# A change to a kernel

A Trainium2 kernel in raw Bass for eight cores. Each change is traced through the code before it is run; then its result is given, and at the end why.

## The inputs

From the reference program:

~~~python
kernel_name = 'mk_seq_preln_d1_jaxref_2048_2ab35a'
def setup_inputs(seed: int = 0):
    np.random.seed(seed)
    _w = jnp.asarray
    def _L0_attn_setup():
        import jax, jax.numpy as jnp
        import numpy as np
        D_MODEL = 2048
        N_QUERY = 4
        N_HEAD = 8
        D_HEAD = D_MODEL // (N_QUERY * N_HEAD)
        D_KV = D_HEAD * N_HEAD
        BATCH, SEQ = (2, 2048)
        key = jax.random.key(seed)
        ks = jax.random.split(key, 5)
        w_scale = 1.0 / np.sqrt(D_MODEL).astype(np.float32)
        x = jax.random.normal(ks[0], (BATCH, SEQ, D_MODEL), jnp.float32)
        Wq = jax.random.normal(ks[1], (D_MODEL, D_MODEL), jnp.float32) * w_scale
        Wk = jax.random.normal(ks[2], (D_KV, D_MODEL), jnp.float32) * w_scale
        Wv = jax.random.normal(ks[3], (D_KV, D_MODEL), jnp.float32) * w_scale
        memory = jax.random.normal(ks[4], (D_KV, D_KV), jnp.float32) * 0.02
        memory_norm = jnp.ones((D_KV, 1), jnp.float32)
        memory_weight = jnp.ones((1,), jnp.float32)
        return dict(x=x, Wq=Wq, Wk=Wk, Wv=Wv, memory=memory, memory_norm=memory_norm, memory_weight=memory_weight)
    _L0_attn_in = _L0_attn_setup()
    def _L0_ffn_setup():
        import jax, jax.numpy as jnp
        import numpy as np
        HIDDEN = 2048
        INTER = 8192
        B, S = (4, 1024)
        def _qmatmul(x, w_int8, scale):
            y = jnp.einsum('bsh,ho->bso', x, w_int8.astype(x.dtype))
            return y * scale
        key = jax.random.key(seed)
        ks = jax.random.split(key, 7)
        x = jax.random.normal(ks[0], (B, S, HIDDEN), dtype=jnp.float32)
        w_gate = jax.random.randint(ks[1], (HIDDEN, INTER), -128, 128, dtype=jnp.int32).astype(jnp.int8)
        w_up = jax.random.randint(ks[2], (HIDDEN, INTER), -128, 128, dtype=jnp.int32).astype(jnp.int8)
        w_down = jax.random.randint(ks[3], (INTER, HIDDEN), -128, 128, dtype=jnp.int32).astype(jnp.int8)
        s_gate = jax.random.uniform(ks[4], (INTER,), dtype=jnp.float32) * 0.02 + 0.001
        s_up = jax.random.uniform(ks[5], (INTER,), dtype=jnp.float32) * 0.02 + 0.001
        s_down = jax.random.uniform(ks[6], (HIDDEN,), dtype=jnp.float32) * 0.02 + 0.001
        return {'x': x, 'w_gate': w_gate, 'w_up': w_up, 'w_down': w_down, 's_gate': s_gate, 's_up': s_up, 's_down': s_down}
    _L0_ffn_in = _L0_ffn_setup()
    _d = {
        "L0_attn_x": _L0_attn_in["x"],
        "L0_attn_Wq": _L0_attn_in["Wq"],
        "L0_attn_Wk": _L0_attn_in["Wk"],
        "L0_attn_Wv": _L0_attn_in["Wv"],
        "L0_attn_memory": _L0_attn_in["memory"],
        "L0_attn_memory_norm": _L0_attn_in["memory_norm"],
        "L0_attn_memory_weight": _L0_attn_in["memory_weight"],
        "L0_ffn_w_gate": _L0_ffn_in["w_gate"],
        "L0_ffn_w_up": _L0_ffn_in["w_up"],
        "L0_ffn_w_down": _L0_ffn_in["w_down"],
        "L0_ffn_s_gate": _L0_ffn_in["s_gate"],
        "L0_ffn_s_up": _L0_ffn_in["s_up"],
        "L0_ffn_s_down": _L0_ffn_in["s_down"],
    }
    _x0 = _d["L0_attn_x"]
    _d["L0_attn_x"] = jax.random.normal(jax.random.fold_in(jax.random.key(seed), 1), (4, 2048, 2048), dtype=_x0.dtype)
    del _x0
    return _d
~~~

## The kernel

This version passes the check below.

~~~python
import contextlib
import numpy as np
import ml_dtypes
import concourse.bass as bass
import concourse.mybir as mybir
from concourse.bass_utils import run_bass_kernel_spmd
F32 = mybir.dt.float32
BF16 = mybir.dt.bfloat16
I8 = mybir.dt.int8
I32 = mybir.dt.int32
AF = mybir.ActivationFunctionType
ALU = mybir.AluOpType
AX = mybir.AxisListType
BF = ml_dtypes.bfloat16
D = 2048
INTER = 8192
EPS = 1e-5
RD = 1.0 / 2048.0
HALF_EXP = 0x1FBD1DF5
BOUND = -1.05 / 8.0
SEM_NAMES = (
    "const", "wv", "wk", "memw", "xs0", "xs1", "xs2", "x1a", "x1b", "out",
    "ring0", "ring1", "ring2", "ring3",
    "bn", "sqrt", "apply", "tr", "trev", "kv", "kvfree", "ksq", "qsq", "vinit", "wcol", "csu",
    "fdone", "ffree", "bias", "sc", "ex", "av", "avfree", "num", "rcp", "pt", "padd", "stat",
    "emin", "eexp", "sigma", "tm", "var2", "sqrt2", "ln2", "th", "fuse", "y", "dve", "pool", "accz",
)
MEM_AT = {6: (0, 0), 9: (0, 1), 12: (0, 2), 15: (0, 3), 22: (1, 0), 25: (1, 1), 28: (1, 2), 31: (1, 3)}
ELU_AT = {p - 1: m for p, m in MEM_AT.items()}
STAT_AT = {7: (0, 0), 10: (0, 1), 13: (0, 2), 16: (0, 3), 23: (1, 0), 26: (1, 1), 29: (1, 2)}
LS_AT = 17
LN2_AT = (18, 19, 20)
V_LS = 24
V_LN = 28
def group_size(key):
    return {"q": 16, "g": 16, "u": 16, "d": 16, "md": 4, "mf": 4}.get(key[0], 1)
def pair_groups(P):
    b, i2 = divmod(P, 16)
    j = i2 + 2
    m = MEM_AT.get(P)
    md = [("md",) + m] if m else []
    mf = [("mf",) + m + (fc,) for fc in range(4)] if m else []
    if b == 0 and j < 16:
        return ([("qn", j - 1, 1)] + md + [("q", j, 0)] + mf[0:2] + [("q", j, 1)] + mf[2:4] + [("qn", j, 0)])
    if P == 14:
        return [("qn", 15, 1)]
    if P == LS_AT:
        return [("ls", 0, 0), ("ls", 0, 1)]
    return md + mf
def ffn_groups(b):
    out = []
    for qt in range(4):
        for it in range(16):
            out += [("g", b, qt, it), ("u", b, qt, it)]
        out += [("d", b, qt, dch) for dch in range(16)]
    return out
PRO_KN = [("kn", m) for m in range(10)]
POST = [("q", 0, 0), ("kn", 10), ("q", 0, 1), ("kn", 11), ("kn", 12), ("qn", 0, 0), ("q", 1, 0), ("kn", 13),
        ("kn", 14), ("kn", 15), ("q", 1, 1), ("qn", 0, 1), ("qn", 1, 0)]
PAIRS = [pair_groups(P) for P in range(32)]
FFN = [ffn_groups(0), ffn_groups(1)]
FFN_ORDER = FFN[0][:V_LS] + [("ls", 1, 0), ("ls", 1, 1)] + FFN[0][V_LS:] + FFN[1]
ORDER = PRO_KN + POST + [g for p in PAIRS for g in p] + FFN_ORDER
GI = {g: i for i, g in enumerate(ORDER)}
FV = {g: v for v, g in enumerate(FFN[0] + FFN[1])}
QI = {(j, b): 2 * j + b for j in range(16) for b in range(2)}
MI = {m: i for i, m in enumerate(MEM_AT.values())}
def steps_of(groups):
    parts = [(g, c) for g in groups for c in range(group_size(g))]
    n = len(parts)
    return [parts[k * n // 16:(k + 1) * n // 16] for k in range(16)]
FILL = [steps_of(p) for p in PAIRS]
DONE = [[g for g, c in FILL[P][k] if c == group_size(g) - 1] for P in range(32) for k in range(16)]
def av_step(kt):
    return {11: 14, 12: 15, 13: 15, 14: 16, 15: 17}.get(kt, kt + 4)
AV_AT = {}
for _P in range(32):
    for _kt in range(16):
        AV_AT.setdefault(16 * _P + av_step(_kt), []).append((_P, _kt))
KV = []
for _i in range(16):
    KV.append(("v", _i))
    if _i % 4 == 3:
        KV += [("k", _i // 4, kc) for kc in range(4)]
KVI = {g: i for i, g in enumerate(KV)}
def unit_of(key):
    return key[1] if key[0] == "q" else 16 + FV[key]
def slot_of(unit):
    return (unit + 2) % 4
def freed_by(unit):
    return ("q", unit, 1) if unit < 16 else (FFN[0] + FFN[1])[unit - 16]
def build_nc():
    nc = bass.Bass("TRN2", target_bir_lowering=False)
    x_d = nc.dram_tensor("x", [2048, D], F32, kind="ExternalInput").ap()
    xt_d = nc.dram_tensor("xt", [16, 128, 1024], F32, kind="ExternalInput").ap()
    wqt_d = nc.dram_tensor("wqt", [16, 128, 2048], F32, kind="ExternalInput").ap()
    wkt_d = nc.dram_tensor("wkt", [4, 128, 2048], F32, kind="ExternalInput").ap()
    wvt_d = nc.dram_tensor("wvt", [128, 8192], F32, kind="ExternalInput").ap()
    mem_d = nc.dram_tensor("memi", [128, 2048], F32, kind="ExternalInput").ap()
    mnorm_d = nc.dram_tensor("mnorm", [128, 512], F32, kind="ExternalInput").ap()
    mw_d = nc.dram_tensor("mw", [128, 1], F32, kind="ExternalInput").ap()
    wf_d = nc.dram_tensor("wf8", [192, 128, 2048], I8, kind="ExternalInput").ap()
    sg_d = nc.dram_tensor("sg", [128, 64], F32, kind="ExternalInput").ap()
    su_d = nc.dram_tensor("su", [128, 64], F32, kind="ExternalInput").ap()
    sd_d = nc.dram_tensor("sd", [128, 16], F32, kind="ExternalInput").ap()
    eyeb_d = nc.dram_tensor("eyeb", [128, 128], BF16, kind="ExternalInput").ap()
    blk_d = nc.dram_tensor("blk", [128, 128], BF16, kind="ExternalInput").ap()
    ones_d = nc.dram_tensor("ones", [128, 128], F32, kind="ExternalInput").ap()
    yt_d = nc.dram_tensor("yt", [16, 128, 1024], F32, kind="ExternalOutput").ap()
    with contextlib.ExitStack() as es:
        def sbt(n, shp, dt):
            return es.enter_context(nc.sbuf_tensor(n, shp, dt))
        def pst(n):
            return es.enter_context(nc.psum_tensor(n, [128, 512], F32))
        eyeb = sbt("eyeb_s", [128, 128], BF16)
        blk = sbt("blk_s", [128, 128], BF16)
        ones = sbt("ones_s", [128, 128], F32)
        mem_s = sbt("mem_s", [128, 4, 512], BF16)
        mnorm = sbt("mnorm_s", [128, 4, 128], BF16)
        mw_s = sbt("mw_s", [128, 1], F32)
        wcol = sbt("wcol", [128, 2], F32)
        epsc = sbt("epsc", [128, 1], F32)
        sg_s = sbt("sg_s", [128, 64], F32)
        su_s = sbt("su_s", [128, 64], F32)
        sd_s = sbt("sd_s", [128, 16], F32)
        bias_s = sbt("bias_s", [128, 64], F32)
        kmq = sbt("kmq", [128, 16], F32)
        kmax = sbt("kmax", [128, 4], F32)
        qm = sbt("qm", [128, 1], F32)
        bnd = sbt("bnd", [128, 1], F32)
        bst = sbt("bst", [128, 2, 24], F32)
        stat = sbt("stat", [128, 2, 8], F32)
        k_fm = sbt("k_fm", [128, 4, 2048], BF16)
        v_tm = sbt("v_tm", [128, 16, 4, 192], BF16)
        q0 = sbt("q0", [128, 16, 512], BF16)
        q1 = sbt("q1", [128, 16, 512], BF16)
        x1a = sbt("x1a", [128, 16, 512], F32)
        x1b = sbt("x1b", [128, 16, 512], F32)
        fused = sbt("fused", [128, 16, 512], BF16)
        ring = sbt("ring", [128, 4, 2048], BF16)
        et = sbt("et", [128, 10, 512], BF16)
        sigma = sbt("sigma", [128, 4, 512], BF16)
        sqb = sbt("sqb", [128, 2, 512], BF16)
        num = sbt("num", [128, 512], BF16)
        den = sbt("den", [128, 512], F32)
        rm = sbt("rm", [128, 512], F32)
        tm = sbt("tm", [128, 2, 512], F32)
        pt = sbt("pt", [128, 512], F32)
        acc = sbt("acc", [128, 2, 512], F32)
        sbank = [pst("ps%d" % i) for i in range(4)]
        avb = [pst("pav0"), pst("pav1")]
        fbank = [pst("pf0"), pst("pf1")]
        tbank = [avb[h][:].bitcast(BF16) for h in range(2)]
        S = {k: es.enter_context(nc.semaphore("s_" + k)) for k in SEM_NAMES}
        qs = [q0, q1]
        x1s = [x1a, x1b]
        lnown = x1b[:].bitcast(BF16).rearrange("p a (h t) -> p (a h) t", h=2)
        lnoth = x1a[:].bitcast(BF16).rearrange("p a (h t) -> p (a h) t", h=2)
        lnq = [lnown[:, 0:16, :], lnown[:, 16:32, :], lnoth[:, 0:16, :], lnoth[:, 16:32, :]]
        wv = q1
        wk = fused[:].rearrange("p a t -> p (a t)").rearrange("p (j f) -> p j f", f=2048)
        ring_flat = ring[:].rearrange("p s f -> p (s f)").bitcast(F32)
        xstage = [ring_flat[:, 0:2048], ring_flat[:, 2048:4096],
                  q0[:].rearrange("p a t -> p (a t)").bitcast(F32)[:, 2048:4096]]
        ringw = [ring[:, s, :].rearrange("p (c m) -> p c m", m=128) for s in range(4)]
        lnst = [et[:, 4 * s:4 * s + 4, :].rearrange("p a t -> p (a t)") for s in range(2)]
        th = et[:, 8:10, :].rearrange("p a t -> p (a t)").bitcast(F32)
        ga = sqb[:, 0, :]
        sig32 = sigma[:].rearrange("p a t -> p (a t)").bitcast(F32)
        nmean = sig32[:, 0:512]
        rstd = sig32[:, 512:1024]
        v_ev = v_tm[:].rearrange("p i a (c d) -> p i a c d", d=64)
        def run_pe(t):
            def transposes(i):
                t.wait_ge(S["apply"], i + 1)
                for h in range(2):
                    if i > 0:
                        t.wait_ge(S["trev"], 2 * i - 1 + h)
                    for c in range(8):
                        cc = 8 * h + c
                        ins = t.transpose(tbank[h][:, c * 128:(c + 1) * 128],
                                          lnst[i % 2][:, cc * 128:(cc + 1) * 128], eyeb[:])
                    ins.then_inc(S["tr"], 1)
            def project_v(i):
                gi = KVI["v", i]
                if i == 0:
                    t.wait_ge(S["wv"], 16)
                t.wait_ge(S["trev"], 2 * i + 2)
                if gi >= 4:
                    t.wait_ge(S["kvfree"], gi - 3)
                for c in range(16):
                    ins = t.matmul(sbank[gi % 4][:], lnq[i // 4][:, c, (i % 4) * 128:(i % 4 + 1) * 128],
                                   wv[:, c, :], start=(c == 0), stop=(c == 15))
                ins.then_inc(S["kv"], 1)
            def project_k(qt, kc):
                gi = KVI["k", qt, kc]
                if qt == 0 and kc == 0:
                    t.wait_ge(S["wk"], 64)
                t.wait_ge(S["kvfree"], gi - 3)
                for c in range(16):
                    ins = t.matmul(sbank[gi % 4][:], wk[:, kc, c * 128:(c + 1) * 128], lnq[qt][:, c, :],
                                   start=(c == 0), stop=(c == 15))
                ins.then_inc(S["kv"], 1)
            def part(key, c):
                kind = key[0]
                gi = GI[key]
                bank = fbank[gi % 2][:]
                n = group_size(key)
                if c == 0 and gi >= 2:
                    t.wait_ge(S["ffree"], gi - 1)
                if kind in ("q", "g", "u", "d"):
                    unit = unit_of(key)
                    if c == 0:
                        t.wait_ge(S["ring%d" % slot_of(unit)], 16 * (unit // 4 + 1))
                    w = ringw[slot_of(unit)][:, c, :]
                    if kind == "q":
                        rhs = lnq[key[2]][:, c, :]
                    elif kind in ("g", "u"):
                        if c == 0 and key[2:] == (0, 0) and kind == "g":
                            t.wait_ge(S["ln2"], 16 * (key[1] + 1))
                        rhs = qs[key[1]][:, c, :]
                    else:
                        if key[3] == 0:
                            t.wait_ge(S["fuse"], 64 * key[1] + 16 * key[2] + c + 1)
                        rhs = fused[:, c, :]
                elif kind == "kn":
                    t.wait_ge(S["ksq"], key[1] + 1)
                    w, rhs = blk[:], sigma[:, key[1] % 4, :]
                elif kind == "qn":
                    t.wait_ge(S["qsq"], QI[key[1:]] + 1)
                    w, rhs = blk[:], sqb[:, key[2], :]
                elif kind == "md":
                    if c == 0:
                        t.wait_ge(S["sigma"], 4 * MI[key[1:3]] + 4)
                    w, rhs = mnorm[:, c, :], sigma[:, c, :]
                elif kind == "mf":
                    w, rhs = mem_s[:, c, key[3] * 128:(key[3] + 1) * 128], sigma[:, c, :]
                else:
                    t.wait_ge(S["stat"], 16 * (key[1] + 1))
                    w, rhs = ones[:], acc[:, key[2], :]
                ins = t.matmul(bank, w, rhs, start=(c == 0), stop=(c == n - 1))
                if c == n - 1:
                    ins.then_inc(S["fdone"], 1)
            def group(key):
                for c in range(group_size(key)):
                    part(key, c)
            def scores(P, k):
                n = 16 * P + k
                kc = P % 4
                q = qs[P // 16]
                if k == 0:
                    t.wait_ge(S["ffree"], GI["q", P % 16, P // 16] + 1)
                if n == 0:
                    t.wait_ge(S["kvfree"], 32)
                if n >= 2:
                    t.wait_ge(S["ex"], 2 * (n - 1))
                t.matmul(sbank[2 * (n % 2)][:], k_fm[0:64, kc, k * 128:(k + 1) * 128], q[0:64, P % 16, :],
                         start=True, stop=True, tile_position=(0, 0))
                t.matmul(sbank[2 * (n % 2) + 1][:], k_fm[64:128, kc, k * 128:(k + 1) * 128], q[64:128, P % 16, :],
                         start=True, stop=True, tile_position=(64, 0)).then_inc(S["sc"], 1)
            def attend(P, kt):
                n = 16 * P + kt
                for s in range(2):
                    t.wait_ge(S["ex"], 2 * n + s + 1)
                    if kt == 0 and P > 0:
                        t.wait_ge(S["avfree"], 2 * P - 1 + s)
                    t.matmul(avb[s][:], v_tm[:, kt, P % 4, 64 * s:64 * s + 128], et[:, (2 * n + s) % 10, :],
                             start=(kt == 0), stop=(kt == 15)).then_inc(S["av"], 1)
            t.wait_ge(S["const"], 16 * 7)
            t.wait_ge(S["memw"], 32)
            transposes(0)
            for i in range(16):
                if i < 15:
                    transposes(i + 1)
                project_v(i)
                if i >= 6:
                    group(("kn", i - 6))
                if i % 4 == 3:
                    for kc in range(4):
                        project_k(i // 4, kc)
            for key in POST:
                group(key)
            t.wait_ge(S["trev"], 32)
            t.wait_ge(S["vinit"], 1)
            for P in range(32):
                for k in range(16):
                    scores(P, k)
                    for key, c in FILL[P][k]:
                        part(key, c)
                    for Pa, kt in AV_AT.get(16 * P + k, ()):
                        attend(Pa, kt)
            for at, key in enumerate(FFN_ORDER):
                group(key)
                if at == 0:
                    attend(31, 14)
                    attend(31, 15)
        def run_dve(v):
            n_own = [0]
            def own(ins):
                n_own[0] += 1
                ins.then_inc(S["dve"], 1)
                return n_own[0]
            v.memset(epsc[:], EPS)
            v.memset(v_tm[:, :, :, 64:128], 1.0).then_inc(S["vinit"], 1)
            v.wait_ge(S["wcol"], 1)
            v.tensor_scalar(out=wcol[:, 1:2], in0=wcol[:, 0:1], scalar1=-1.0, scalar2=1.0,
                            op0=ALU.mult, op1=ALU.add).then_inc(S["csu"], 1)
            v.tensor_scalar(out=sg_s[:], in0=sg_s[:], scalar1=0.5, scalar2=None,
                            op0=ALU.mult).then_inc(S["csu"], 1)
            v.wait_ge(S["csu"], 2)
            v.tensor_tensor(su_s[:], su_s[:], sg_s[:], ALU.mult).then_inc(S["csu"], 1)
            def st(i, c):
                return stat[:, i % 2, c:c + 1]
            def moments(i):
                v.wait_ge(S["xs%d" % (i % 3)], 16 * (i // 3 + 1))
                for c in range(4):
                    ins = v.bn_stats(bst[:, i % 2, 6 * c:6 * c + 6], xstage[i % 3][:, c * 512:(c + 1) * 512])
                n = own(ins)
                v.wait_ge(S["dve"], n)
                v.bn_aggr(stat[:, i % 2, 0:2], bst[:, i % 2, :]).then_inc(S["bn"], 1)
            def normalize(i):
                v.wait_ge(S["sqrt"], i + 1)
                n = own(v.reciprocal(st(i, 3), st(i, 2)))
                v.wait_ge(S["dve"], n)
                n = own(v.scalar_tensor_tensor(out=st(i, 4), in0=st(i, 0), scalar=-1.0, in1=st(i, 3),
                                               op0=ALU.mult, op1=ALU.mult))
                if i >= 2:
                    v.wait_ge(S["tr"], 2 * i - 2)
                v.wait_ge(S["dve"], n)
                v.tensor_scalar(out=lnst[i % 2], in0=xstage[i % 3], scalar1=st(i, 3), scalar2=st(i, 4),
                                op0=ALU.mult, op1=ALU.add).then_inc(S["apply"], 1)
            def k_square(m):
                qt, kc = divmod(m, 4)
                if m >= 4:
                    v.wait_ge(S["fdone"], GI["kn", m - 4] + 1)
                v.wait_ge(S["kvfree"], KVI["k", qt, kc] + 1)
                kk = k_fm[:, kc, qt * 512:(qt + 1) * 512]
                v.tensor_tensor(sigma[:, kc, :], kk, kk, ALU.mult).then_inc(S["ksq"], 1)
            def bias_of(j, b, n):
                P = 16 * b + j
                v.wait_ge(S["ffree"], n)
                n = own(v.tensor_tensor(bnd[:], qm[:], kmax[:, j % 4:j % 4 + 1], ALU.mult))
                v.wait_ge(S["dve"], n)
                n = own(v.tensor_scalar(out=bnd[:].bitcast(I32), in0=bnd[:].bitcast(I32), scalar1=1, scalar2=None,
                                        op0=ALU.logical_shift_right))
                v.wait_ge(S["dve"], n)
                n = own(v.tensor_scalar(out=bnd[:].bitcast(I32), in0=bnd[:].bitcast(I32), scalar1=HALF_EXP,
                                        scalar2=None, op0=ALU.add))
                v.wait_ge(S["dve"], n)
                for s in range(2):
                    for to in range(2):
                        ins = v.tensor_scalar(out=bias_s[64 * to:64 * to + 64, 2 * P + s:2 * P + s + 1],
                                              in0=bnd[64 * s:64 * s + 64, :], scalar1=BOUND, scalar2=None,
                                              op0=ALU.mult)
                ins.then_inc(S["bias"], 1)
            def evacuate(key):
                kind = key[0]
                gi = GI[key]
                bank = fbank[gi % 2][:]
                v.wait_ge(S["fdone"], gi + 1)
                if kind == "kn":
                    m = key[1]
                    v.reduce_max(kmq[:, (m % 4) * 4 + m // 4:(m % 4) * 4 + m // 4 + 1], bank,
                                 axis=AX.X).then_inc(S["ffree"], 1)
                    if m >= 12:
                        v.wait_ge(S["ffree"], gi + 1)
                        own(v.reduce_max(kmax[:, m - 12:m - 11], kmq[:, (m - 12) * 4:(m - 12) * 4 + 4], axis=AX.X))
                elif kind == "q":
                    j, b = key[1:]
                    if j == 0 and b == 1:
                        v.wait_ge(S["kv"], 32)
                    v.tensor_copy(qs[b][:, j, :], bank).then_inc(S["ffree"], 1)
                    if j > 0:
                        v.wait_ge(S["fdone"], GI["qn", j - 1, b] + 1)
                    v.wait_ge(S["ffree"], gi + 1)
                    v.tensor_tensor(sqb[:, b, :], qs[b][:, j, :], qs[b][:, j, :], ALU.mult).then_inc(S["qsq"], 1)
                elif kind == "qn":
                    j, b = key[1:]
                    v.wait_ge(S["dve"], n_own[0])
                    v.reduce_max(qm[:], bank, axis=AX.X).then_inc(S["ffree"], 1)
                    bias_of(j, b, gi + 1)
                elif kind == "md":
                    for c in range(4):
                        ins = v.reciprocal(rm[:, c * 128:(c + 1) * 128], bank[:, c * 128:(c + 1) * 128])
                    ins.then_inc(S["ffree"], 1)
                    v.wait_ge(S["ffree"], gi + 1)
                elif kind == "mf":
                    at = 4 * MI[key[1:3]] + key[3]
                    if at >= 2:
                        v.wait_ge(S["padd"], at - 1)
                    v.scalar_tensor_tensor(out=tm[:, at % 2, :], in0=bank, scalar=wcol[:, 0:1], in1=rm[:],
                                           op0=ALU.mult, op1=ALU.mult).then_inc(S["ffree"], 1)
                elif kind == "ls":
                    if key[2] == 0:
                        v.tensor_scalar(out=nmean, in0=bank, scalar1=-RD, scalar2=None,
                                        op0=ALU.mult).then_inc(S["ffree"], 1)
                    else:
                        v.tensor_scalar(out=rstd, in0=bank, scalar1=RD, scalar2=EPS,
                                        op0=ALU.mult, op1=ALU.add).then_inc(S["ffree"], 1)
                        v.wait_ge(S["ffree"], gi + 1)
                        n = own(v.tensor_tensor(rm[:], nmean, nmean, ALU.mult))
                        v.wait_ge(S["dve"], n)
                        v.tensor_tensor(rstd, rstd, rm[:], ALU.subtract).then_inc(S["var2"], 1)
                elif kind == "g":
                    v.wait_ge(S["th"], 64 * key[1] + 16 * key[2] + key[3] + 1)
                    v.scalar_tensor_tensor(out=ga, in0=th, scalar=1.0, in1=bank, op0=ALU.add,
                                           op1=ALU.mult).then_inc(S["ffree"], 1)
                elif kind == "u":
                    b, qt, it = key[1:]
                    v.wait_ge(S["ffree"], gi)
                    v.scalar_tensor_tensor(out=fused[:, it, :], in0=bank,
                                           scalar=su_s[:, 16 * qt + it:16 * qt + it + 1], in1=ga,
                                           op0=ALU.mult, op1=ALU.mult).then_inc(S["fuse"], 1)
                    v.wait_ge(S["fuse"], 64 * b + 16 * qt + it + 1)
                    v.engine_nop().then_inc(S["ffree"], 1)
                else:
                    b, qt, dch = key[1:]
                    v.scalar_tensor_tensor(out=x1s[b][:, dch, :], in0=bank, scalar=sd_s[:, dch:dch + 1],
                                           in1=x1s[b][:, dch, :], op0=ALU.mult, op1=ALU.add
                                           ).then_inc(S["ffree"], 1)
            def av_out(P):
                if P > 0:
                    v.wait_ge(S["pt"], P)
                v.wait_ge(S["av"], 32 * P + 31)
                v.tensor_scalar(out=num[0:64, :], in0=avb[0][0:64, :], scalar1=wcol[0:64, 1:2], scalar2=None,
                                op0=ALU.mult).then_inc(S["num"], 1)
                v.tensor_copy(den[0:64, :], avb[0][64:128, :]).then_inc(S["avfree"], 1)
                v.wait_ge(S["av"], 32 * P + 32)
                v.tensor_scalar(out=num[64:128, :], in0=avb[1][64:128, :], scalar1=wcol[64:128, 1:2], scalar2=None,
                                op0=ALU.mult).then_inc(S["num"], 1)
                v.tensor_copy(den[64:128, :], avb[1][0:64, :]).then_inc(S["avfree"], 1)
            def den_part(P, c):
                if c == 0:
                    v.wait_ge(S["avfree"], 2 * P + 2)
                v.reciprocal(den[:, c * 128:(c + 1) * 128], den[:, c * 128:(c + 1) * 128]).then_inc(S["rcp"], 1)
            def elu_min(m, i4):
                b, qg = m
                if i4 == 0:
                    prev = MI[m] - 1
                    if prev >= 0:
                        v.wait_ge(S["fdone"], GI[("mf",) + list(MI)[prev] + (3,)] + 1)
                    else:
                        v.wait_ge(S["fdone"], GI["kn", 15] + 1)
                    if b == 1 and qg == 0:
                        v.wait_ge(S["ln2"], 16)
                v.tensor_scalar(out=sigma[:, i4, :], in0=qs[b][:, 4 * qg + i4, :], scalar1=0.0, scalar2=None,
                                op0=ALU.min).then_inc(S["emin"], 1)
            def elu_max(m, i4):
                b, qg = m
                v.wait_ge(S["eexp"], 4 * MI[m] + i4 + 1)
                v.scalar_tensor_tensor(out=sigma[:, i4, :], in0=sigma[:, i4, :], scalar=-1.0,
                                       in1=qs[b][:, 4 * qg + i4, :], op0=ALU.add, op1=ALU.max
                                       ).then_inc(S["sigma"], 1)
            def ln2_scale(b):
                v.wait_ge(S["sqrt2"], b + 1)
                for c in range(4):
                    n = own(v.reciprocal(rstd[:, c * 128:(c + 1) * 128], rstd[:, c * 128:(c + 1) * 128]))
                v.wait_ge(S["dve"], n)
                n = own(v.tensor_tensor(nmean, nmean, rstd, ALU.mult))
                v.wait_ge(S["dve"], n)
            def ln2_chunk(b, c):
                if c == 0:
                    v.wait_ge(S["padd"], 16 * (b + 1))
                n = own(v.tensor_tensor(tm[:, c % 2, :], x1s[b][:, c, :], rstd, ALU.mult))
                v.wait_ge(S["dve"], n)
                v.tensor_tensor(qs[b][:, c, :], tm[:, c % 2, :], nmean, ALU.add).then_inc(S["ln2"], 1)
            v.wait_ge(S["const"], 16 * 7)
            moments(0)
            for i in range(16):
                if i < 15:
                    moments(i + 1)
                normalize(i)
                if i >= 8:
                    evacuate(("kn", i - 8))
                if i >= 5:
                    k_square(i - 5)
            evacuate(("kn", 8))
            evacuate(("kn", 9))
            for m in range(11, 14):
                k_square(m)
            for key in POST:
                evacuate(key)
                if key in (("kn", 10), ("kn", 11)):
                    k_square(key[1] + 4)
            for P in range(32):
                elu = ELU_AT.get(P)
                for k in range(16):
                    for key in DONE[16 * P + k]:
                        evacuate(key)
                    if P > 0:
                        if k == 1:
                            av_out(P - 1)
                        if 4 <= k < 8:
                            den_part(P - 1, k - 4)
                    if elu and 8 <= k < 12:
                        elu_min(elu, k - 8)
                    if elu and 10 <= k < 14:
                        elu_max(elu, k - 10)
                    if P == LS_AT and k == 15:
                        ln2_scale(0)
                    if P in LN2_AT and k >= 10:
                        c = 6 * LN2_AT.index(P) + k - 10
                        if c < 16:
                            ln2_chunk(0, c)
            for at, key in enumerate(FFN_ORDER):
                evacuate(key)
                if at == 0:
                    av_out(31)
                if 1 <= at < 5:
                    den_part(31, at - 1)
                if at == V_LN:
                    ln2_scale(1)
                if V_LN < at <= V_LN + 16:
                    ln2_chunk(1, at - V_LN - 1)
        def run_act(a):
            a.wait_ge(S["const"], 16 * 7)
            a.activation(wcol[:, 0:1], mw_s[:], AF.Sigmoid).then_inc(S["wcol"], 1)
            def root(i):
                a.wait_ge(S["bn"], i + 1)
                a.activation(stat[:, i % 2, 2:3], stat[:, i % 2, 1:2], AF.Sqrt, bias=epsc[:]).then_inc(S["sqrt"], 1)
            def tile_out(i):
                for h in range(2):
                    a.wait_ge(S["tr"], 2 * i + h + 1)
                    a.activation(lnq[i // 4][:, 8 * h:8 * h + 8, (i % 4) * 128:(i % 4 + 1) * 128],
                                 tbank[h].rearrange("p (c t) -> p c t", t=128), AF.Copy).then_inc(S["trev"], 1)
            def kv_out(key):
                gi = KVI[key]
                a.wait_ge(S["kv"], gi + 1)
                if key[0] == "v":
                    a.activation(v_ev[:, key[1], :, 0:3:2, :],
                                 sbank[gi % 4][:].rearrange("p (a c d) -> p a c d", c=2, d=64),
                                 AF.Copy).then_inc(S["kvfree"], 1)
                else:
                    a.activation(k_fm[:, key[2], key[1] * 512:(key[1] + 1) * 512], sbank[gi % 4][:],
                                 AF.Copy).then_inc(S["kvfree"], 1)
            a.wait_ge(S["vinit"], 1)
            root(0)
            for i in range(16):
                if i < 15:
                    root(i + 1)
                tile_out(i)
                if i > 0:
                    kv_out(("v", i - 1))
                    if (i - 1) % 4 == 3:
                        for kc in range(4):
                            kv_out(("k", (i - 1) // 4, kc))
            kv_out(("v", 15))
            for kc in range(4):
                kv_out(("k", 3, kc))
            for P in range(32):
                b, j = divmod(P, 16)
                elu = ELU_AT.get(P)
                for k in range(16):
                    n = 16 * P + k
                    if k == 0:
                        a.wait_ge(S["bias"], QI[j, b] + 1)
                    a.wait_ge(S["sc"], n + 1)
                    for s in range(2):
                        if n >= 5:
                            a.wait_ge(S["av"], 2 * (n - 5) + s + 1)
                        a.activation(et[:, (2 * n + s) % 10, :], sbank[2 * (n % 2) + s][:], AF.Exp,
                                     bias=bias_s[:, 2 * P + s:2 * P + s + 1], scale=0.125).then_inc(S["ex"], 1)
                    if elu and 9 <= k < 13:
                        a.wait_ge(S["emin"], 4 * MI[elu] + k - 9 + 1)
                        a.activation(sigma[:, k - 9, :], sigma[:, k - 9, :], AF.Exp).then_inc(S["eexp"], 1)
                    if P == LS_AT and k == 15:
                        a.wait_ge(S["var2"], 1)
                        a.activation(rstd, rstd, AF.Sqrt).then_inc(S["sqrt2"], 1)
            a.wait_ge(S["csu"], 3)
            for key in FFN_ORDER:
                if key[0] == "g":
                    b, qt, it = key[1:]
                    a.wait_ge(S["fdone"], GI[key] + 1)
                    if GI[key] > GI["g", 0, 0, 0]:
                        a.wait_ge(S["ffree"], GI[key] - 1)
                    a.activation(th, fbank[GI[key] % 2][:], AF.Tanh,
                                 scale=sg_s[:, 16 * qt + it:16 * qt + it + 1]).then_inc(S["th"], 1)
                elif key == ("ls", 1, 1):
                    a.wait_ge(S["var2"], 2)
                    a.activation(rstd, rstd, AF.Sqrt).then_inc(S["sqrt2"], 1)
        def run_pool(g):
            n_own = [0]
            def own(ins):
                n_own[0] += 1
                ins.then_inc(S["pool"], 1)
                return n_own[0]
            def load(unit):
                s = slot_of(unit)
                if unit < 4:
                    g.wait_ge(S["apply"], 14 if s >= 2 else 16)
                else:
                    g.wait_ge(S["fdone"], GI[freed_by(unit - 4)] + 1)
                src = wqt_d[unit] if unit < 16 else wf_d[(unit - 16) % 192]
                g.dma_start(out=ring[:, s, :], in_=src, single_packet=True).then_inc(S["ring%d" % s], 16)
            def pair_sum(P):
                b, c = divmod(P, 16)
                if c == 0:
                    g.wait_ge(S["x1a" if b == 0 else "x1b"], 16)
                g.wait_ge(S["num"], 2 * P + 2)
                g.wait_ge(S["rcp"], 4 * P + 4)
                g.wait_ge(S["pool"], n_own[0])
                n_mem = sum(1 for p in MEM_AT if p <= P)
                n_mom = sum(1 for p in STAT_AT if p <= P)
                if n_mem:
                    g.wait_ge(S["padd"], 4 * n_mem)
                if n_mom:
                    g.wait_ge(S["stat"], 4 * n_mom)
                g.tensor_tensor(pt[:], num[:], den[:], ALU.mult).then_inc(S["pt"], 1)
                g.wait_ge(S["pt"], P + 1)
                own(g.tensor_tensor(x1s[b][:, c, :], x1s[b][:, c, :], pt[:], ALU.add))
            def mem_sum(m):
                b, qg = m
                for fc in range(4):
                    at = 4 * MI[m] + fc
                    g.wait_ge(S["ffree"], GI["mf", b, qg, fc] + 1)
                    g.wait_ge(S["pool"], n_own[0])
                    c = 4 * qg + fc
                    g.tensor_tensor(x1s[b][:, c, :], x1s[b][:, c, :], tm[:, at % 2, :],
                                    ALU.add).then_inc(S["padd"], 1)
            def moments(m):
                b, qg = m
                if m == (1, 0):
                    g.wait_ge(S["fdone"], GI["ls", 0, 1] + 1)
                    g.memset(acc[:], 0.0).then_inc(S["accz"], 1)
                g.wait_ge(S["accz"], b + 1)
                g.wait_ge(S["padd"], 4 * MI[m] + 4)
                for c in range(4 * qg, 4 * qg + 4):
                    g.wait_ge(S["pool"], n_own[0])
                    if c > 0:
                        g.wait_ge(S["stat"], 16 * b + c)
                    xc = x1s[b][:, c, :]
                    own(g.tensor_tensor(pt[:], xc, xc, ALU.mult))
                    own(g.tensor_tensor(acc[:, 0, :], acc[:, 0, :], xc, ALU.add))
                    g.wait_ge(S["pool"], n_own[0])
                    g.tensor_tensor(acc[:, 1, :], acc[:, 1, :], pt[:], ALU.add).then_inc(S["stat"], 1)
            g.dma_start(out=wv[:].rearrange("p c f -> p (c f)"), in_=wvt_d[:], single_packet=True
                        ).then_inc(S["wv"], 16)
            for kc in range(4):
                g.dma_start(out=wk[:, kc, :], in_=wkt_d[kc], single_packet=True).then_inc(S["wk"], 16)
            g.dma_start(out=mem_s[:].rearrange("p c f -> p (c f)"), in_=mem_d[:]).then_inc(S["memw"], 16)
            g.dma_start(out=mnorm[:].rearrange("p c f -> p (c f)"), in_=mnorm_d[:]).then_inc(S["memw"], 16)
            g.memset(acc[:], 0.0).then_inc(S["accz"], 1)
            for unit in range(4):
                load(unit)
            for P in range(32):
                if P < 16:
                    load(P + 4)
                if P > 0:
                    pair_sum(P - 1)
                if P in MEM_AT:
                    mem_sum(MEM_AT[P])
                if P in STAT_AT:
                    moments(STAT_AT[P])
            for unit in range(20, 400):
                load(unit)
                if unit == 21:
                    pair_sum(31)
                    moments((1, 3))
        def run_sync(y):
            for dst, src in ((eyeb, eyeb_d), (blk, blk_d), (ones, ones_d), (sg_s, sg_d), (su_s, su_d),
                             (sd_s, sd_d), (mw_s, mw_d)):
                y.dma_start(out=dst[:], in_=src[:]).then_inc(S["const"], 16)
            for i in range(16):
                if i >= 3:
                    y.wait_ge(S["apply"], i - 2)
                y.dma_start(out=xstage[i % 3], in_=x_d[i * 128:(i + 1) * 128, :]).then_inc(S["xs%d" % (i % 3)], 16)
            y.wait_ge(S["kv"], 32)
            y.dma_start(out=x1a[:], in_=xt_d[:, :, 0:512].rearrange("c p t -> p c t")).then_inc(S["x1a"], 16)
            y.wait_ge(S["fdone"], GI["q", 15, 1] + 1)
            y.dma_start(out=x1b[:], in_=xt_d[:, :, 512:1024].rearrange("c p t -> p c t")).then_inc(S["x1b"], 16)
            for b in range(2):
                for dch in range(16):
                    y.wait_ge(S["ffree"], GI["d", b, 3, dch] + 1)
                    y.dma_start(out=yt_d[dch, :, b * 512:(b + 1) * 512], in_=x1s[b][:, dch, :]
                                ).then_inc(S["out"], 16)
            y.wait_ge(S["out"], 16 * 32)
        with nc.Block() as block:
            block.tensor(run_pe)
            block.vector(run_dve)
            block.scalar(run_act)
            block.sync(run_sync)
            block.gpsimd(run_pool)
    return nc
_NC_CACHE = []
def kernel(L0_attn_x, L0_attn_Wq, L0_attn_Wk, L0_attn_Wv, L0_attn_memory,
           L0_attn_memory_norm, L0_attn_memory_weight, L0_ffn_w_gate,
           L0_ffn_w_up, L0_ffn_w_down, L0_ffn_s_gate, L0_ffn_s_up,
           L0_ffn_s_down):
    x = np.asarray(L0_attn_x, np.float32)
    Wq = np.asarray(L0_attn_Wq, np.float32)
    Wk = np.asarray(L0_attn_Wk, np.float32)
    Wv = np.asarray(L0_attn_Wv, np.float32)
    memory = np.asarray(L0_attn_memory, np.float32)
    mnorm = np.asarray(L0_attn_memory_norm, np.float32)
    mw = np.asarray(L0_attn_memory_weight, np.float32)
    wg8 = np.asarray(L0_ffn_w_gate, np.int8)
    wu8 = np.asarray(L0_ffn_w_up, np.int8)
    wd8 = np.asarray(L0_ffn_w_down, np.int8)
    sg = np.asarray(L0_ffn_s_gate, np.float32)
    su = np.asarray(L0_ffn_s_up, np.float32)
    sd = np.asarray(L0_ffn_s_down, np.float32)
    wqt = np.ascontiguousarray(
        Wq.T.reshape(16, 128, 16, 128).transpose(2, 1, 0, 3).reshape(16, 128, 2048))
    wkt = np.ascontiguousarray(
        Wk.T.reshape(16, 128, 4, 128).transpose(2, 1, 0, 3).reshape(4, 128, 2048))
    wvt = np.ascontiguousarray(
        Wv.T.reshape(16, 128, 512).transpose(1, 0, 2).reshape(128, 8192))
    memt = np.ascontiguousarray(
        memory.reshape(4, 128, 512).transpose(1, 0, 2).reshape(128, 2048))
    mnt = np.ascontiguousarray(np.broadcast_to(
        mnorm[:, 0].reshape(4, 128).T.reshape(128, 4, 1), (128, 4, 128)).reshape(128, 512))
    mwb = np.ascontiguousarray(np.broadcast_to(mw.reshape(1, 1), (128, 1)))
    wgt = wg8.reshape(16, 128, 64, 128).transpose(2, 1, 0, 3).reshape(4, 16, 1, 128, 2048)
    wut = wu8.reshape(16, 128, 64, 128).transpose(2, 1, 0, 3).reshape(4, 16, 1, 128, 2048)
    wgu = np.concatenate([wgt, wut], axis=2).reshape(4, 32, 128, 2048)
    wdt = wd8.reshape(4, 16, 128, 16, 128).transpose(0, 3, 2, 1, 4).reshape(4, 16, 128, 2048)
    wf8 = np.ascontiguousarray(np.concatenate([wgu, wdt], axis=1).reshape(192, 128, 2048))
    sgt = np.ascontiguousarray(sg.reshape(64, 128).T)
    sut = np.ascontiguousarray(su.reshape(64, 128).T)
    sdt = np.ascontiguousarray(sd.reshape(16, 128).T)
    eyeb = np.eye(128, dtype=BF)
    blk = np.zeros((128, 128), BF)
    blk[0:64, 0:64] = 1
    blk[64:128, 64:128] = 1
    ones = np.ones((128, 128), np.float32)
    if not _NC_CACHE:
        _NC_CACHE.append(build_nc())
    nc = _NC_CACHE[0]
    in_maps = []
    for core in range(8):
        b, h = core // 2, core % 2
        xb = x[b]
        if h == 0:
            xc = xb
        else:
            xc = np.concatenate([xb[1024:2048], xb[0:1024]], axis=0)
        xt = np.ascontiguousarray(xc[0:1024].T.reshape(16, 128, 1024))
        in_maps.append(dict(
            x=np.ascontiguousarray(xc), xt=xt, wqt=wqt, wkt=wkt, wvt=wvt, memi=memt,
            mnorm=mnt, mw=mwb, wf8=wf8, sg=sgt, su=sut, sd=sdt,
            eyeb=eyeb, blk=blk, ones=ones))
    res = run_bass_kernel_spmd(nc, in_maps, core_ids=list(range(8)))
    out = np.empty((4, 2048, 2048), np.float32)
    for core in range(8):
        b, h = core // 2, core % 2
        yt = np.asarray(res.results[core]["yt"], np.float32)
        out[b, h * 1024:(h + 1) * 1024, :] = yt.reshape(2048, 1024).T
    return out
~~~

## The check

Each version is built for the chip and then run in the instruction-level simulator with its race detector on. The run must end, and the outputs must be finite and agree with the reference within bounds. A version can fail by a data race, a semaphore race, a deadlock, NaN or inf, wrong values, a read of memory that it has not written, or a refusal by the build. The simulator fills memory that was never written with NaN and refuses most reads of bytes that still belong to an earlier tile. The race detector takes semaphore waits and drains, with what follows from them, as order. Queue order serves between TensorE's matmuls and transposes, except in the row-tile case below; on another engine it does not order a compute instruction's write after an earlier compute instruction's read, whatever the distance. It also counts as data races, when nothing orders them, two engines on one PSUM bank and 32-partition quadrant, reads included; two matmuls from different row tiles of one tiling mode into one bank and quadrant; and two Pool instructions in which different Q7 cores both read or both write the same 16 partitions, the cores being counted from each operand's start partition. A wait on an engine's compute instruction covers its earlier compute instructions. Most reads of SBUF or PSUM bytes last written under another tensor's name are refused, padding included.

## Change 1, to the kernel above

~~~diff
--- before.py
+++ after.py
@@ -19,7 +19,7 @@
 HALF_EXP = 0x1FBD1DF5
 BOUND = -1.05 / 8.0
 SEM_NAMES = (
-    "const", "wv", "wk", "memw", "xs0", "xs1", "xs2", "x1a", "x1b", "out",
+    "const", "wv", "wk", "memw", "xs0", "xs1", "xs2", "x1a", "x1b", "x1c", "out",
     "ring0", "ring1", "ring2", "ring3",
     "bn", "sqrt", "apply", "tr", "trev", "kv", "kvfree", "ksq", "qsq", "vinit", "wcol", "csu",
     "fdone", "ffree", "bias", "sc", "ex", "av", "avfree", "num", "rcp", "pt", "padd", "stat",
@@ -30,23 +30,26 @@
 STAT_AT = {7: (0, 0), 10: (0, 1), 13: (0, 2), 16: (0, 3), 23: (1, 0), 26: (1, 1), 29: (1, 2)}
 LS_AT = 17
 LN2_AT = (18, 19, 20)
+Q1_AT = {14: (2,), 15: (3,), 16: (4, 5), 17: (6,), 18: (7, 8), 19: (9, 10), 20: (11,), 21: (12, 13), 22: (14,),
+         23: (15,)}
 V_LS = 24
 V_LN = 28
 def group_size(key):
     return {"q": 16, "g": 16, "u": 16, "d": 16, "md": 4, "mf": 4}.get(key[0], 1)
 def pair_groups(P):
-    b, i2 = divmod(P, 16)
-    j = i2 + 2
     m = MEM_AT.get(P)
     md = [("md",) + m] if m else []
     mf = [("mf",) + m + (fc,) for fc in range(4)] if m else []
-    if b == 0 and j < 16:
-        return ([("qn", j - 1, 1)] + md + [("q", j, 0)] + mf[0:2] + [("q", j, 1)] + mf[2:4] + [("qn", j, 0)])
-    if P == 14:
-        return [("qn", 15, 1)]
-    if P == LS_AT:
-        return [("ls", 0, 0), ("ls", 0, 1)]
-    return md + mf
+    ls = [("ls", 0, 0), ("ls", 0, 1)] if P == LS_AT else []
+    if P == 0:
+        return [("qn", 1, 1), ("q", 2, 0)]
+    if P < 14:
+        return [("qn", P + 1, 0)] + md + [("q", P + 2, 0)] + mf
+    if P not in Q1_AT:
+        return ([("qn", 15, 1)] if P == 24 else []) + md + mf
+    js = Q1_AT[P]
+    prev = ("qn", 15, 0) if P == 14 else ("qn", js[0] - 1, 1)
+    return [prev] + ls + md + [("q", j, 1) for j in js] + mf + [("qn", j, 1) for j in js[:-1]]
 def ffn_groups(b):
     out = []
     for qt in range(4):
@@ -63,7 +66,7 @@
 ORDER = PRO_KN + POST + [g for p in PAIRS for g in p] + FFN_ORDER
 GI = {g: i for i, g in enumerate(ORDER)}
 FV = {g: v for v, g in enumerate(FFN[0] + FFN[1])}
-QI = {(j, b): 2 * j + b for j in range(16) for b in range(2)}
+QI = {g[1:]: i for i, g in enumerate(g for g in ORDER if g[0] == "q")}
 MI = {m: i for i, m in enumerate(MEM_AT.values())}
 def steps_of(groups):
     parts = [(g, c) for g in groups for c in range(group_size(g))]
@@ -84,11 +87,15 @@
         KV += [("k", _i // 4, kc) for kc in range(4)]
 KVI = {g: i for i, g in enumerate(KV)}
 def unit_of(key):
-    return key[1] if key[0] == "q" else 16 + FV[key]
+    if key[0] == "q":
+        return key[1] + 14 if key[2] == 1 and key[1] >= 2 else key[1]
+    return 30 + FV[key]
 def slot_of(unit):
     return (unit + 2) % 4
 def freed_by(unit):
-    return ("q", unit, 1) if unit < 16 else (FFN[0] + FFN[1])[unit - 16]
+    if unit < 30:
+        return ("q", unit, 1) if unit < 2 else ("q", unit, 0) if unit < 16 else ("q", unit - 14, 1)
+    return (FFN[0] + FFN[1])[unit - 30]
 def build_nc():
     nc = bass.Bass("TRN2", target_bir_lowering=False)
     x_d = nc.dram_tensor("x", [2048, D], F32, kind="ExternalInput").ap()
@@ -496,11 +503,11 @@
                         elu_min(elu, k - 8)
                     if elu and 10 <= k < 14:
                         elu_max(elu, k - 10)
-                    if P == LS_AT and k == 15:
+                    if P == LS_AT + 1 and k == 8:
                         ln2_scale(0)
                     if P in LN2_AT and k >= 10:
-                        c = 6 * LN2_AT.index(P) + k - 10
-                        if c < 16:
+                        c = 6 * LN2_AT.index(P) + k - 12
+                        if c >= 0:
                             ln2_chunk(0, c)
             for at, key in enumerate(FFN_ORDER):
                 evacuate(key)
@@ -563,7 +570,7 @@
                     if elu and 9 <= k < 13:
                         a.wait_ge(S["emin"], 4 * MI[elu] + k - 9 + 1)
                         a.activation(sigma[:, k - 9, :], sigma[:, k - 9, :], AF.Exp).then_inc(S["eexp"], 1)
-                    if P == LS_AT and k == 15:
+                    if P == LS_AT + 1 and k == 3:
                         a.wait_ge(S["var2"], 1)
                         a.activation(rstd, rstd, AF.Sqrt).then_inc(S["sqrt2"], 1)
             a.wait_ge(S["csu"], 3)
@@ -590,12 +597,14 @@
                     g.wait_ge(S["apply"], 14 if s >= 2 else 16)
                 else:
                     g.wait_ge(S["fdone"], GI[freed_by(unit - 4)] + 1)
-                src = wqt_d[unit] if unit < 16 else wf_d[(unit - 16) % 192]
+                src = wqt_d[unit if unit < 16 else unit - 14] if unit < 30 else wf_d[(unit - 30) % 192]
                 g.dma_start(out=ring[:, s, :], in_=src, single_packet=True).then_inc(S["ring%d" % s], 16)
             def pair_sum(P):
                 b, c = divmod(P, 16)
                 if c == 0:
                     g.wait_ge(S["x1a" if b == 0 else "x1b"], 16)
+                if P == 24:
+                    g.wait_ge(S["x1c"], 16)
                 g.wait_ge(S["num"], 2 * P + 2)
                 g.wait_ge(S["rcp"], 4 * P + 4)
                 g.wait_ge(S["pool"], n_own[0])
@@ -643,17 +652,19 @@
             for unit in range(4):
                 load(unit)
             for P in range(32):
-                if P < 16:
+                if P < 14:
                     load(P + 4)
+                for j in Q1_AT.get(P, ()):
+                    load(j + 16)
                 if P > 0:
                     pair_sum(P - 1)
                 if P in MEM_AT:
                     mem_sum(MEM_AT[P])
                 if P in STAT_AT:
                     moments(STAT_AT[P])
-            for unit in range(20, 400):
+            for unit in range(32, 414):
                 load(unit)
-                if unit == 21:
+                if unit == 33:
                     pair_sum(31)
                     moments((1, 3))
         def run_sync(y):
@@ -666,8 +677,12 @@
                 y.dma_start(out=xstage[i % 3], in_=x_d[i * 128:(i + 1) * 128, :]).then_inc(S["xs%d" % (i % 3)], 16)
             y.wait_ge(S["kv"], 32)
             y.dma_start(out=x1a[:], in_=xt_d[:, :, 0:512].rearrange("c p t -> p c t")).then_inc(S["x1a"], 16)
+            y.wait_ge(S["fdone"], GI["q", 15, 0] + 1)
+            y.dma_start(out=x1b[:, 0:8, :], in_=xt_d[0:8, :, 512:1024].rearrange("c p t -> p c t")
+                        ).then_inc(S["x1b"], 16)
             y.wait_ge(S["fdone"], GI["q", 15, 1] + 1)
-            y.dma_start(out=x1b[:], in_=xt_d[:, :, 512:1024].rearrange("c p t -> p c t")).then_inc(S["x1b"], 16)
+            y.dma_start(out=x1b[:, 8:16, :], in_=xt_d[8:16, :, 512:1024].rearrange("c p t -> p c t")
+                        ).then_inc(S["x1c"], 16)
             for b in range(2):
                 for dch in range(16):
                     y.wait_ge(S["ffree"], GI["d", b, 3, dch] + 1)
~~~

### Trace

1. Hunks in order.
   - `SEM_NAMES` gains `"x1c"`.
   - `Q1_AT` is new, and `pair_groups` is rewritten. All `("q", j, 0)` now fall in pairs 0..13, and `("q", j, 1)` for j=2..15 in pairs 14..23. `ls` moves to the front of pair 17.
   - `QI` follows the order of q groups in `ORDER`.
   - `unit_of`/`freed_by`: weights for j>=2, b=1 are loaded a second time as units 16..29. FFN units start at 30 instead of 16.
   - DVE `ln2_scale(0)` moves to P=18, k=8, and the chunks shift by two steps. The ACT root moves to P=18, k=3.
   - Pool: `load` sources, the `x1c` wait in `pair_sum(24)`, the load schedule, and the tail `range(32, 414)` with `if unit == 33`.
   - Sync: the x1b load is split into rows 0:8 and 8:16.

2. Does the group order cover everything once, and in a consistent order? P=0 gives qn(1,1), q(2,0). P=7 gives qn(8,0), q(9,0). P=13 gives qn(14,0), q(15,0). P=14 gives qn(15,0), q(2,1). P=16 gives qn(3,1), q(4,1), q(5,1), qn(4,1). P=23 gives qn(14,1), q(15,1), and P=24 gives qn(15,1). The qn order equals the q order, so `S["bias"]` and `S["qsq"]` both match `QI[..]+1`. Pair 18 needs qn(2,1), which is in pair 15; pair 31 needs qn(15,1), in pair 24. Every use comes later than its producer.

3. In pair 16, does `evacuate(q(5,1))` hang on a later group? It waits `fdone` for qn(4,1), which PE issues after q(5,1). Before that wait DVE has already done the copy with its `ffree` increment. PE's qn(4,1) needs `ffree >= gi-1`, met by q(4,1), and `qsq` from q(4,1). With 34 parts, step 15 holds parts 31..33, so both groups finish in one step. PE can go on, and DVE is released.

4. Two qn groups now stand back to back (qn(4,1), qn(5,1)). Is rewriting `bnd` ordered after the four earlier reads of it? `bias_of` opens with `v.wait_ge(S["ffree"], n)` on the `reduce_max` just issued. A wait on that DVE instruction covers the earlier ones. `qm` is guarded by `v.wait_ge(S["dve"], n_own[0])`.

5. `ls` at P=17: the parts are qn, ls, ls, 16×q, 19 in all, so the two ls groups fall in steps 1 and 2. PE waits `stat >= 16`, given by Pool's `moments((0,3))` in its iteration 16 after `pair_sum(15)`. That needs `rcp >= 64` from DVE at P=16, k=4..7. Nothing in that chain needs P=17, so this costs a stall only. `var2` is set at P=17; ACT takes it at (18,3), and DVE waits `sqrt2` at (18,8). Chunks: P=18 gives c=0..3, P=19 c=4..9, P=20 c=10..15. `elu_min((1,0), 0)` at P=21 still waits `ln2 >= 16`, so sigma is not overwritten too early.

6. The split x1b load. `lnq[0]` is bf16 chunks 0..15 of x1b, which are fp32 rows 0..7; `lnq[1]` is rows 8..15. The first DMA waits for q(15,0), the last reader of `lnq[0]`; the second waits for q(15,1). Pool touches rows 8 and up first in `pair_sum(24)`, in iteration 25, behind `x1c >= 16`; `mem_sum((1,2))` is in iteration 28. Both halves are covered. DMA completion semaphores are waited at the full 16, which is what the Trainium skill's DMA page asks for before the data may be taken as landed.

7. Ring schedule. Initial units are 0..3; P=0..13 load 4..17; P=14 loads 18; P=16 loads 20, 21; P=21 loads 28, 29; P=22 loads 30; P=23 loads 31. Use: q(9,1) and q(10,1) at P=19 are units 23 and 24, loaded in Pool iteration 18, whose start depends on DVE only up to P=17. q(12,1), q(13,1) at P=21 are units 26 and 27, loaded in iterations 19 and 20. `load(24)` waits q(6,1) at P=17. Sources: unit 16 reads `wqt_d[2]`, unit 29 reads `wqt_d[15]`, unit 30 reads `wf_d[0]`, unit 413 reads `wf_d[191]`. The waits up to here can be met.

8. The tail: `for unit in range(32, 414): load(unit)` then `if unit == 33: pair_sum(31)`. Unit 32 is FFN index 2 (`freed_by(28)` = q(14,1)), and unit 33 is FFN index 3 (`freed_by(29)` = q(15,1)). So when Pool enters `pair_sum(31)`, FFN indices 0..3 are loaded. Before the change, unit 21 was index 5, so six FFN units preceded it. Does `pair_sum(31)` need more than four?

9. `pair_sum(31)` waits `S["rcp"] >= 4*31+4 = 128`, thus all four `den_part(31, c)`. In DVE's last loop `evacuate(key)` comes first and then `if 1 <= at < 5: den_part(31, at - 1)`. `den_part(31, 3)` is at `at == 4`, behind `evacuate(FFN_ORDER[4])`. With `V_LS = 24` the first entries are g0, u0, g1, u1, g2, so index 4 is `("g", 0, 0, 2)`.

10. Its `evacuate` waits `fdone` for that group (and `th`, itself behind the same `fdone`). On PE, `unit_of` gives 30+4 = 34, slot (34+2)%4 = 0, and the wait is `ring0 >= 16*(34//4+1) = 144`. Slot 0 has had units 2, 6, 10, 14, 18, 22, 26, 30: eight loads, 128. The ninth is `load(34)`, which Pool issues only after `pair_sum(31)` and `moments((1, 3))`.

11. The cycle is closed: Pool waits `rcp` 128 (it holds 127), DVE waits `fdone` of g(0,0,2), PE waits `ring0` 144, and that increment is behind Pool's own wait. Pool issues its stream in order and no other engine loads the ring. No timing alters it.

12. Weighing. The early pairs, the reordered normalisation, the split x1b load and the new ring units close on their waits, and no new operand form appears. The one fault is the index in `if unit == 33`, which sits two FFN units too early for the reciprocals spread over five FFN groups. It is met on every schedule, at the start of the FFN. The forecast is a hang.

Verdict before the run: it deadlocks (chance of passing: 3 in 100).

### Result

The version deadlocked.

~~~text
DeadlockException: Deadlock detected!
simulate(): machine quiescent with 5 timeline(s) still parked — deadlock:
  Core 0: PE waits for PL, PL waits for DVE, DVE waits for PE.
  Core 0: PE is stuck at I-5593 (EventSemaphore, just before kernel.py:248): s_ring0 (Sem111) is 128 and must be >= 144. PL I-19467 (DMACopy, kernel.py:601) would add 16, but comes 34 instructions after I-19433, where PL is stuck; 94 more instructions would add to it.
  Core 0: PL is stuck at I-19433 (EventSemaphore, just after kernel.py:601): s_rcp (Sem135) is 127 and must be >= 128. DVE I-14203 (Reciprocal, kernel.py:442) would add 1, but comes 3 instructions after I-14200, where DVE is stuck.
  Core 0: DVE is stuck at I-14200 (EventSemaphore, just before kernel.py:413): s_fdone (Sem127) is 126 and must be >= 127. PE I-5609 (Matmult, kernel.py:248) would add 1, but comes 16 instructions after I-5593, where PE is stuck; 381 more instructions would add to it.
  Core 0: ACT is stuck at I-18349 (EventSemaphore, just before kernel.py:583): s_fdone (Sem127) is 126 and must be >= 127. PE I-5609 (Matmult, kernel.py:248) would add 1, but comes 16 instructions after I-5593, where PE is stuck; 381 more instructions would add to it.
  Core 0: SP is stuck at I-18773 (EventSemaphore, just before kernel.py:689): s_ffree (Sem128) is 126 and must be >= 301. DVE I-14202 (TensorScalarPtr, kernel.py:413) would add 1, but comes 2 instructions after I-14200, where DVE is stuck; 381 more instructions would add to it.
~~~

## Trying a fix

Steps 8 to 10 found it: `s_rcp` 127 of 128 is `den_part(31, 3)`, `s_fdone` 126 of 127 is `("g", 0, 0, 2)`, `s_ring0` 128 of 144 is `load(34)`. `if unit == 33` must become 35, FFN index 5 as before, so unit 34 loads before `pair_sum(31)`.

~~~diff
--- before.py
+++ after.py
@@ -665,5 +665,5 @@
             for unit in range(32, 414):
                 load(unit)
-                if unit == 33:
+                if unit == 35:
                     pair_sum(31)
                     moments((1, 3))
~~~

Loads 34 and 35 wait only for the first two FFN groups, whose weights are units 30 and 31, already loaded. DVE then reaches `den_part(31, 3)` and Pool passes at 128. The group `ls` of the second half stands at index 24, behind `moments((1, 3))`, as in the passing kernel. Group counts and bank parity at the FFN are unchanged. What remains is a wrong value in the reordered pairs, or a race further on, hidden because the run stopped early. Chance of passing: 92 in 100.

The patched version passed the check.

The run confirms that with unit 34 loaded first the whole program ends within its bounds; it was not run on a chip. The patch cures the fault, and gives up only the start of `pair_sum(31)` two loads earlier.

The cause's "must become 35" is false: `den_part(31, 3)` needs FFN index 4, so by the code `unit == 34`, not run, would open the cycle too. No run tested the reordering hunks alone.

## Why change 1 failed

The code decides the case: an increment that stands behind its own queue's wait cannot serve the producers of that wait, whatever the timing. Before the change, `unit == 21` kept FFN index 4 ahead of the wait. A chip would hang too (not run); the Trainium skill's page on debugging hangs names unsatisfiable semaphore waits as a cause.

The trace in hindsight. Steps 9 to 11 decided it.

Step 1: "All `("q", j, 0)` now fall in pairs 0..13" is false: j = 2..15 do, while `POST` holds `("q", 0, 0)` and `("q", 1, 0)`. Its "`ls` moves to the front of pair 17" is false too: `[prev] + ls` puts `qn(5,1)` first, as step 5 lists, and before the change `ls` was all of that pair.

Step 11: "no other engine loads the ring" is false: `run_sync` stages x through `xstage[0]` and `xstage[1]`, which are ring bytes. No other engine increments `ring0`, so the cycle stands.

Step 12: "reciprocals spread over five FFN groups" is false: `1 <= at < 5` is four groups, and the last needs five evacuated. Its "two FFN units too early" is false as a measure of the need: one unit more would do, and two restores the old position.

The patched version keeps the rest of the change, so for this simulator its pass settles the doubts of steps 2 to 7.

To carry over. When a change renumbers ring-buffer units, recompute each literal unit index at which the loading queue stops to wait, and check that every unit needed by the producers of that wait is loaded before it.
